# Last sweep: later placement of two row turns on the tensor engine, and alternating result buffers for the output stores

A Trainium2 kernel in raw Bass, reviewed for correctness before it was run.

## The reference

~~~python
import numpy as np
import jax
import jax.numpy as jnp
def _softmax(x, axis=-1):
    return jax.nn.softmax(x, axis=axis)
def _gelu(x):
    return jax.nn.gelu(x, approximate=True)
def _silu(x):
    return jax.nn.silu(x)
def _sigmoid(x):
    return jax.nn.sigmoid(x)
def _layernorm(x, axis=-1, eps=1e-05):
    m = jnp.mean(x, axis=axis, keepdims=True)
    v = jnp.var(x, axis=axis, keepdims=True)
    return (x - m) / jnp.sqrt(v + eps)
def _scatter_add(tgt, idx, src, axis=0):
    return tgt.at[idx].add(src)
def _segment_sum(src, seg, n):
    return jax.ops.segment_sum(src, seg, n)
kernel_name = 'mk_adj_resnorm_d2_adj_r2_2e3fe5'
def setup_inputs(seed: int=0):
    np.random.seed(seed)
    _w = jnp.asarray
    def _rec_inputs():
        import jax
        import jax.numpy as jnp
        _gk = jax.random.key(seed)
        x = 0.0001732 + 1 * jax.random.normal(jax.random.fold_in(_gk, 1), (5120, 64), jnp.float32)
        _w = (1.0 + jnp.arange(5120, dtype=jnp.float32)) ** (-0.5)
        _w = _w / _w.mean()
        _pij = jnp.clip(0.003125 * _w[:, None] * _w[None, :], 0.0, 1.0)
        _a = jax.random.uniform(jax.random.fold_in(_gk, 2), (5120, 5120)) < _pij
        _af = _a.astype(jnp.float32)
        _af = _af * jax.random.uniform(jax.random.fold_in(_gk, 3), (5120, 5120), jnp.float32, 0.05, 0.02)
        adj = _af
        return (x, adj)
    x, adj = _rec_inputs()
    def _L0_gnn_setup():
        import jax, jax.numpy as jnp
        import numpy as np
        N_USERS = 2048
        N_ITEMS = 3072
        EMB = 64
        LN_EPS = 1e-05
        key = jax.random.key(seed)
        ks = jax.random.split(key, 10)
        N = N_USERS + N_ITEMS
        ego = jax.random.normal(ks[0], (N, EMB), jnp.float32)
        adj = (jax.random.uniform(ks[1], (N, N), jnp.float32) < 0.01).astype(jnp.float32) * 0.02
        xav = float(np.sqrt(6.0 / (EMB + EMB)))
        W_u = jax.random.uniform(ks[2], (EMB, EMB), jnp.float32, -xav, xav)
        W_i = jax.random.uniform(ks[3], (EMB, EMB), jnp.float32, -xav, xav)
        diag_u = jax.random.uniform(ks[4], (N_USERS,), jnp.float32, 0.99, 1.01)
        diag_i = jax.random.uniform(ks[5], (N_ITEMS,), jnp.float32, 0.99, 1.01)
        par_u = jax.random.uniform(ks[6], (2,), jnp.float32, 0.0, 0.99)
        par_i = jax.random.uniform(ks[7], (2,), jnp.float32, 0.0, 0.99)
        ln_gamma = jnp.ones((EMB,), jnp.float32)
        ln_beta = jnp.zeros((EMB,), jnp.float32)
        return {'ego_embeddings': ego, 'adj': adj, 'W_u': W_u, 'diag_u': diag_u, 'par_u': par_u, 'W_i': W_i, 'diag_i': diag_i, 'par_i': par_i, 'ln_gamma': ln_gamma, 'ln_beta': ln_beta}
    _L0_gnn_all = _L0_gnn_setup()
    _L0_gnn_in = {k: v for k, v in _L0_gnn_all.items() if k in ('W_u', 'diag_u', 'par_u', 'W_i', 'diag_i', 'par_i', 'ln_gamma', 'ln_beta')}
    del _L0_gnn_all
    def _L1_gnn_setup():
        import jax, jax.numpy as jnp
        import numpy as np
        N, F_IN, F_OUT, K = (8192, 64, 64, 3)
        key = jax.random.key(seed)
        k1, k2, k3, k4 = jax.random.split(key, 4)
        x = jax.random.normal(k1, (N, F_IN), dtype=jnp.float32)
        L_tilde = jax.random.normal(k2, (N, N), dtype=jnp.float32) / np.float32(np.sqrt(N))
        stdv = 1.0 / np.sqrt(F_OUT)
        weights = jax.random.uniform(k3, (K + 1, F_IN, F_OUT), dtype=jnp.float32, minval=-stdv, maxval=stdv)
        bias = jax.random.uniform(k4, (F_OUT,), dtype=jnp.float32, minval=-stdv, maxval=stdv)
        return {'x': x, 'L_tilde': L_tilde, 'weights': weights, 'bias': bias}
    _L1_gnn_all = _L1_gnn_setup()
    _L1_gnn_in = {k: v for k, v in _L1_gnn_all.items() if k in ('weights', 'bias')}
    del _L1_gnn_all
    return {'x': x, 'adj': adj, 'L0_gnn_W_u': _L0_gnn_in['W_u'], 'L0_gnn_diag_u': _L0_gnn_in['diag_u'], 'L0_gnn_par_u': _L0_gnn_in['par_u'], 'L0_gnn_W_i': _L0_gnn_in['W_i'], 'L0_gnn_diag_i': _L0_gnn_in['diag_i'], 'L0_gnn_par_i': _L0_gnn_in['par_i'], 'L0_gnn_ln_gamma': _L0_gnn_in['ln_gamma'], 'L0_gnn_ln_beta': _L0_gnn_in['ln_beta'], 'L1_gnn_weights': _L1_gnn_in['weights'], 'L1_gnn_bias': _L1_gnn_in['bias']}
def reference(x, adj, L0_gnn_W_u, L0_gnn_diag_u, L0_gnn_par_u, L0_gnn_W_i, L0_gnn_diag_i, L0_gnn_par_i, L0_gnn_ln_gamma, L0_gnn_ln_beta, L1_gnn_weights, L1_gnn_bias):
    import jax
    import jax.numpy as jnp
    def _L0_gnn_ref(ego_embeddings, adj, W_u, diag_u, par_u, W_i, diag_i, par_i, ln_gamma, ln_beta):
        import jax, jax.numpy as jnp
        import numpy as np
        N_USERS = 2048
        N_ITEMS = 3072
        EMB = 64
        LN_EPS = 1e-05
        nu = diag_u.shape[0]
        res = ego_embeddings
        ego_u = ego_embeddings[:nu]
        ego_i = ego_embeddings[nu:]
        u = par_u[0] * par_u[1] * (diag_u[:, None] * ego_u @ W_u) + ego_u
        i = par_i[0] * par_i[1] * (diag_i[:, None] * ego_i @ W_i) + ego_i
        e = jnp.concatenate([u, i], axis=0)
        h = adj @ (adj.T @ e)
        mu = jnp.mean(h, axis=-1, keepdims=True)
        var = jnp.var(h, axis=-1, keepdims=True)
        out = (h - mu) * jax.lax.rsqrt(var + LN_EPS) * ln_gamma + ln_beta + res
        return out
    def _L1_gnn_ref(x, L_tilde, weights, bias):
        import jax, jax.numpy as jnp
        import numpy as np
        N, F_IN, F_OUT, K = (8192, 64, 64, 3)
        T_prev = x
        out = T_prev @ weights[0]
        T_curr = L_tilde @ x
        out = out + T_curr @ weights[1]
        for k in range(2, K + 1):
            T_next = 2.0 * (L_tilde @ T_curr) - T_prev
            out = out + T_next @ weights[k]
            T_prev, T_curr = (T_curr, T_next)
        return out + bias
    x = _layernorm(x + _L0_gnn_ref(x, adj, L0_gnn_W_u, L0_gnn_diag_u, L0_gnn_par_u, L0_gnn_W_i, L0_gnn_diag_i, L0_gnn_par_i, L0_gnn_ln_gamma, L0_gnn_ln_beta), axis=-1)
    x = _layernorm(x + _L1_gnn_ref(x, adj, L1_gnn_weights, L1_gnn_bias), axis=-1)
    return x
_drawn_inputs = setup_inputs
def setup_inputs(seed=0):
    import zlib
    import numpy as np
    out = dict(_drawn_inputs(seed))
    spreads = {'L0_gnn_ln_gamma': (1.0, 0.2), 'L0_gnn_ln_beta': (0.0, 0.1)}
    factors = {'L0_gnn_diag_u': 8.0, 'L0_gnn_W_i': 6.07, 'L0_gnn_diag_i': 8.0}
    for name, (base, spread) in spreads.items():
        noise = np.random.default_rng([zlib.crc32(name.encode()), seed]).standard_normal(out[name].shape)
        drawn = base * np.exp(spread * noise) if base else spread * noise
        out[name] = jnp.asarray(drawn.astype(out[name].dtype))
    for name, factor in factors.items():
        out[name] = (out[name] * factor).astype(out[name].dtype)
    return out
~~~

## The kernel before

This version passed the check below.

~~~python
import numpy as np
import concourse.bass as bass
import concourse.mybir as mybir
from concourse.alu_op_type import AluOpType as ALU
F32 = mybir.dt.float32
ACT = mybir.ActivationFunctionType
N, D = 5120, 64
USERS = 2048
P = 128
BLK = 512
SUB = BLK // P
NB = N // BLK
TILES = N // P
FUSED = 5
PLAIN = NB - FUSED
RING = NB
EPS = 1e-5
LO, HI = slice(0, D), slice(D, 2 * D)
def unit_of(s, i):
    return NB * s + (i if s % 2 == 0 else NB - 1 - i)
def row_of(u):
    return u // NB, (u % NB if (u // NB) % 2 == 0 else NB - 1 - u % NB)
UNITS = 4 * NB
def row_blocks(s, i):
    if s == 0 and i < PLAIN:
        return ([("single", j, LO, -1) for j in range(i, PLAIN)]
                + [("pair", j, None, unit_of(0, j)) for j in range(i)])
    if s == 0:
        return [("pair", j, None, unit_of(0, j)) for j in range(PLAIN)]
    if s == 1:
        return ([("single", j, HI, unit_of(0, j)) for j in range(min(PLAIN, i), i + 1)]
                + [("pair", j, None, unit_of(1, j)) for j in range(NB - 1, i, -1)])
    if s == 2:
        return ([("single", i, LO, unit_of(1, i))]
                + [("pair", j, None, unit_of(2, j)) for j in range(i)])
    js = list(range(NB - 1, i - 1, -1))
    if i in (NB - 2, NB - 3):
        js.reverse()
    return [("single", j, HI, unit_of(2, j)) for j in js]
AHEAD = {NB: [(NB, 0), (NB, 1), (NB, 2), (NB + 1, 0), (NB + 1, 1), (NB + 1, 2)],
         2 * NB: [(2 * NB + 1, 0), (2 * NB + 2, 0)],
         3 * NB: [(3 * NB + 1, 0), (3 * NB + 2, 0), (3 * NB + 2, 1)]}
EARLY = [block for blocks in AHEAD.values() for block in blocks]
def sweep_order():
    for u in range(UNITS):
        row = row_blocks(*row_of(u))
        own = [m for m in range(len(row)) if (u, m) not in EARLY]
        work = [("block", *block) for block in AHEAD.get(u, [])]
        at_once = not work and row[own[0]][3] == u - 1
        work += [("block", u, m) for m in own]
        work.insert(0 if at_once else 1, ("turn", u, 0))
        yield from work
def has(kind, u):
    return any(b[0] == kind for b in row_blocks(*row_of(u)))
def stays(j):
    return j == NB - 1
def dve_sums(u):
    return row_of(u) != (3, 0)
def act_sums(u):
    s, i = row_of(u)
    return s > 0 or i >= PLAIN
def act_saves(u):
    return row_of(u)[0] < 3 and has("pair", u)
def upto(flag, u):
    return sum(flag(v) for v in range(u + 1))
def both(u):
    return has("single", u) and has("pair", u)
def projection(u):
    return u - NB
def projections_in(u):
    if u == 2 * NB:
        return [u - 2, u - 1]
    return [u - 2] if NB <= u - 2 < 2 * NB - 2 else []
LANES = 2
LEFT = tuple(range(FUSED - 1, PLAIN))
COLS = NB
ALL_PLAIN = NB * (FUSED - 1)
ALL_OUT = 1 + LANES * (FUSED - 1)
LAST_H = (("left", 1), ("left", 3), ("left", 5), ("left", 7), ("left", 9),
          (0, 1), (0, 2), (0, 3), (1, 1), (2, 1))
assert len(LEFT) == 1 and len(LAST_H) == NB
ALL_H = FUSED * NB
def by_pe(b):
    return b % 2 == 1
def by_pe_first(b):
    return b % 4 != 0
PE_FIRST = sum(by_pe_first(b) for b in range(NB))
ALL_BY_PE = PE_FIRST + NB // 2 * (FUSED - 1)
def h_before(i):
    return ZEROED + (FUSED - 1) * NB + i + 1
ZEROED = 2
class Steps:
    def __init__(self, eng, sem):
        self.eng, self.sem, self.base, self.n = eng, sem, 0, 0
    def link(self, ins):
        self.n += 1
        ins.then_inc(self.sem, 1)
        self.eng.wait_ge(self.sem, self.base + self.n)
def build(nc, a_nat, a_tr, x, xT, diag, rows, weights, out):
    from contextlib import ExitStack
    ctx = ExitStack()
    with ctx:
        def sb(name, shape):
            return ctx.enter_context(nc.sbuf_tensor(name, shape, F32))
        def sem(name):
            return ctx.enter_context(nc.semaphore(name))
        ring = sb("ring", [P, RING, SUB, BLK])
        kept = sb("kept", [P, NB, SUB, BLK])
        ops = sb("ops", [P, TILES, 2 * D])
        acc = sb("acc", [P, TILES, D])
        save = sb("save", [P, NB, BLK])
        sums = sb("sums", [P, 2, BLK])
        tmp = sb("tmp", [P, SUB, D])
        work = sb("work", [P, SUB, D])
        pfused = sb("pfused", [P, SUB, D])
        result = pfused
        feat = sb("feat", [P, BLK])
        ident = sb("ident", [P, P])
        w_pair = sb("w_pair", [P, 2 * D])
        w_z = sb("w_z", [P, 2 * D])
        w_w = sb("w_w", [P, 2 * D])
        rows_sb = sb("rows_sb", [P, 3 * D + 4])
        gamma_sb, beta_sb, bias_sb = (rows_sb[:, n * D:(n + 1) * D] for n in range(3))
        par_sb = rows_sb[:, 3 * D:]
        diag_sb, coef = sb("diag_sb", [P, TILES]), sb("coef", [P, 2])
        stats, mv = sb("stats", [P, SUB, 6]), sb("mv", [P, SUB, 2])
        veps, rstd, minus_half = sb("veps", [P, SUB]), sb("rstd", [P, SUB]), sb("minus_half", [P, SUB])
        xT_sb = save[:, 0:NB // 2, :].rearrange("p b c -> p (b c)")
        w_in = feat[:, 0:8 * D]
        w_ui, w_ii, w10_in, w32_in, w22_in, w33_in = (w_in[:, a * D:b * D] for a, b in (
            (0, 2), (2, 4), (4, 5), (5, 6), (6, 7), (7, 8)))
        bank = [ctx.enter_context(nc.psum_tensor(f"bank{n}", [P, BLK], F32)) for n in range(8)]
        PAIR_BANK, TURN_BANK, PROJ_BANK = 4, 6, 7
        COL_BANK = 3
        def single_bank_of(u):
            return (u + 2) % 4
        loaded = [sem(f"loaded{n}") for n in range(RING)]
        xT_in = [sem(f"xT_in{n}") for n in range(2)]
        x_in = [sem(f"x_in{n}") for n in range(2)]
        inputs_in = sem("inputs_in")
        weights_ready = sem("weights_ready")
        const_step = sem("const_step")
        xw_done = sem("xw_done")
        e_ready = sem("e_ready")
        plain_used = sem("plain_used")
        fused_done = sem("fused_done")
        slice_turned = sem("slice_turned")
        slice_kept = sem("slice_kept")
        block_kept = sem("block_kept")
        col_out = sem("col_out")
        col_turned = sem("col_turned")
        col_ready = sem("col_ready")
        h_done = sem("h_done")
        h_saved = sem("h_saved")
        blocks_used = sem("blocks_used")
        singles_done = sem("singles_done")
        row_done = sem("row_done")
        sum_a, sum_d = sem("sum_a"), sem("sum_d")
        saved = sem("saved")
        row_turned = sem("row_turned")
        row_ready = sem("row_ready")
        pair_turned = sem("pair_turned")
        feat_ready = sem("feat_ready")
        proj_done = sem("proj_done")
        proj_used = sem("proj_used")
        var_ready, rstd_ready = sem("var_ready"), sem("rstd_ready")
        dve_step = sem("dve_step")
        result_ready = sem("result_ready")
        stored = sem("stored")
        block = ctx.enter_context(nc.Block())
        INPUTS = 3
        NORMS = 3 * NB
        GROUPS = TILES // SUB // 2
        def group_bank(g):
            return 1 + g
        def slot_of(b, lane):
            return (LANES * b + lane) % RING
        def loads_of(q, b, lane):
            return 1 + LANES * NB // RING * (q - 1) + (LANES * b + lane) // RING + 1
        def plain_count(q, b):
            return NB * (q - 1) + b + 1
        def turned_before(q, b):
            return (PE_FIRST if by_pe(b) else NB - PE_FIRST) + NB // 2 * (q - 1) + b // 2
        def turned_before_first(b):
            return sum(by_pe_first(n) == by_pe_first(b) for n in range(b))
        def turned_count(q, lane):
            return LANES * q + lane
        PARTS = (slice(0, SUB), slice(SUB, TILES // 2))
        x_half = x.rearrange("p (h t) d -> p h t d", h=2)
        acc_half = acc[:, :, :].rearrange("p (h t) d -> p h t d", h=2)
        @block.sync
        def _(sp):
            def load(slot, src):
                sp.dma_start(ring[:, slot], src).then_inc(loaded[slot], 16)
            def wait_used(q, m):
                b, lane = m // LANES, m % LANES
                if lane:
                    sp.wait_ge(plain_used, plain_count(q, b))
                elif by_pe(b):
                    sp.wait_ge(slice_turned, SUB * (turned_before(q, b) + 1))
                else:
                    sp.wait_ge(block_kept, turned_before(q, b) + 1)
            def half_turn(q, half):
                for m in range(RING * half, RING * half + RING):
                    b, lane = m // LANES, m % LANES
                    if half:
                        wait_used(q, m - RING)
                    elif isinstance(q, int):
                        if by_pe_first(m):
                            sp.wait_ge(slice_turned, SUB * (turned_before_first(m) + 1))
                        else:
                            sp.wait_ge(block_kept, turned_before_first(m) + 1)
                            sp.wait_ge(slice_turned, SUB * (turned_before_first(m + 1) + 1))
                    else:
                        wait_used(q - 1, m + RING)
                    col = (q + PLAIN, q - 1)[lane]
                    load(slot_of(b, lane), a_nat[bass.ds(col * NB + b, 1)].rearrange("o p c -> p (o c)")
                         .rearrange("p (a c) -> p a c", a=SUB))
            sp.dma_start(w_in, weights).then_inc(inputs_in, 16)
            sp.dma_start(diag_sb[:, :], diag).then_inc(inputs_in, 16)
            sp.dma_start(rows_sb[:, :], rows.partition_broadcast(P)).then_inc(inputs_in, 16)
            for n, part in enumerate(PARTS):
                nodes = slice(part.start * P, part.stop * P)
                sp.dma_start(xT_sb[:, nodes], xT[:, nodes]).then_inc(xT_in[n], 16)
                sp.dma_start(acc_half[:, :, part], x_half[:, :, part]).then_inc(x_in[n], 16)
                for b in ((0,) if n == 0 else range(1, NB)):
                    load(b, a_nat[PLAIN * NB + b].rearrange("p (a c) -> p a c", a=SUB))
            half_turn(1, 0)
            with sp.Fori(1, FUSED - 1) as q:
                half_turn(q, 1)
                half_turn(q + 1, 0)
            half_turn(FUSED - 1, 1)
            for col in LEFT:
                for b in range(NB):
                    wait_used(FUSED - 1, LANES * NB - RING + b)
                    load(b, a_nat[col * NB + b].rearrange("p (a c) -> p a c", a=SUB))
            gone = []
            counted = 0
            for what, u, m in sweep_order():
                i, row = row_of(u)[1], row_blocks(*row_of(u))
                j = row[m][1]
                if what == "turn" or stays(j):
                    continue
                n = len(gone)
                if n < RING:
                    sp.wait_ge(plain_used, ALL_PLAIN + n + 1)
                else:
                    sp.wait_ge(*gone[n - RING])
                load(n % RING, a_tr[i * NB + j].rearrange("p (a c) -> p a c", a=SUB))
                if m == len(row) - 1:
                    gone.append((row_done, u + 1))
                elif both(u) and row[m][0] == "single" and row[m + 1][0] == "pair":
                    gone.append((singles_done, upto(both, u)))
                else:
                    counted += 1
                    gone.append((blocks_used, counted))
        @block.tensor
        def _(pe):
            def single(into, lhs, rhs, first=True, last=True):
                for a in range(SUB):
                    ins = nc.tensor.matmul(bank[into][LO if a % 2 == 0 else HI, :], lhs(a), rhs(a),
                                           start=first and a < 2, stop=last and a >= 2)
                return ins
            def transposes(into, src):
                for a in range(SUB):
                    ins = nc.tensor.transpose(bank[into][:, a * P:(a + 1) * P], src(a), ident[:, :])
                return ins
            pe.wait_ge(inputs_in, 16 * INPUTS)
            def x_products(groups):
                for g in groups:
                    if g < 2:
                        pe.wait_ge(xT_in[g], 16)
                    for a in range(SUB):
                        t = SUB * g + a
                        ins = nc.tensor.matmul(bank[group_bank(g)][:, a * P:(a + 1) * P],
                                               xT_sb[:, t * P:(t + 1) * P], w_ui if t * P < USERS else w_ii,
                                               start=True, stop=True)
                    ins.then_inc(xw_done, 1)
            x_products(range(1))
            def column_block(b, slot, at, into):
                pe.wait_ge(loaded[slot], at)
                return single(into, lambda a: ops[:, SUB * b + a, HI], lambda a: ring[:, slot, a, :],
                              b == 0, b == NB - 1)
            def turn_column(count, lane, first=False):
                pe.wait_ge(col_out, count)
                if not first:
                    pe.wait_ge(col_ready, count - 1)
                transposes(COL_BANK, lambda a: sums[:, lane, a * P:(a + 1) * P]).then_inc(col_turned, 1)
            def add_h(q, b, into=PAIR_BANK):
                if b == 0:
                    pe.wait_ge(col_ready, turned_count(q + 1, 0) - 1)
                    pe.wait_ge(slice_kept, SUB * turned_before(q + 1, 1))
                if b in (0, NB - 2):
                    pe.wait_ge(block_kept, turned_before(q + 1, 0) - (1 if b == 0 else 0))
                pe.wait_ge(h_saved, ZEROED + NB * q + b - 1)
                single(into + b % 2, lambda a: pfused[:, a, :],
                       lambda a: kept[:, b, a, :]).then_inc(h_done, 1)
            def turn_block(b, slot, before, slices, first):
                for k in slices:
                    if not (first and before + k < 2):
                        pe.wait_ge(slice_kept, before + k - 1)
                    transposes(TURN_BANK + k % 2, lambda a: ring[:, slot, a, k * P:(k + 1) * P]
                               ).then_inc(slice_turned, 1)
            for b in range(NB):
                if b < GROUPS:
                    pe.wait_ge(e_ready, 2 * b + 1)
                elif b == GROUPS:
                    pe.wait_ge(e_ready, 2 * GROUPS)
                if b == 1:
                    pe.wait_ge(const_step, 3)
                ins = column_block(b, b, 16, 0)
                if b == NB - 1:
                    ins.then_inc(fused_done, 1)
                if b and by_pe_first(b - 1):
                    turn_block(b - 1, b - 1, SUB * turned_before_first(b - 1), (2, 3), True)
                if b == 0:
                    x_products(range(1, GROUPS))
                if by_pe_first(b):
                    turn_block(b, b, SUB * turned_before_first(b), (0, 1), True)
            turn_block(b, b, SUB * turned_before_first(b), (2, 3), True)
            turn_column(1, 0, first=True)
            def turn(q):
                pe.wait_ge(col_out, turned_count(q, 0) - 1)
                for b in range(NB):
                    for lane in range(LANES):
                        ins = column_block(b, slot_of(b, lane), 16 * loads_of(q, b, lane), lane)
                        if lane:
                            ins.then_inc(plain_used, 1)
                        elif b == NB - 1:
                            ins.then_inc(fused_done, 1)
                        if b and lane == 0:
                            add_h(q - 1, b - 1)
                        if b and by_pe(b - 1):
                            turn_block(b - 1, slot_of(b - 1, 0), SUB * turned_before(q, b - 1),
                                       (2 * lane, 2 * lane + 1), False)
                add_h(q - 1, NB - 1)
                turn_column(turned_count(q, 0), 0)
                turn_block(NB - 1, slot_of(NB - 1, 0), SUB * turned_before(q, NB - 1), range(SUB), False)
                turn_column(turned_count(q, 1), 1)
            with pe.Fori(1, FUSED) as q:
                turn(q)
            pe.wait_ge(col_out, ALL_OUT)
            for b in range(NB):
                column_block(b, b, 16 * loads_of(FUSED, 0, 0), 0).then_inc(plain_used, 1)
                if ("left", b) in LAST_H:
                    add_h(FUSED - 1, LAST_H.index(("left", b)), TURN_BANK)
            state = {"n": 0, "ready": 0}
            def need_row(u):
                if u + 1 > state["ready"]:
                    pe.wait_ge(row_ready, u + 1)
                    state["ready"] = u + 1
            def turn_last(u):
                if u == 0:
                    return turn_column(COLS, 0)
                v = u - 1
                into = single_bank_of(v)
                pe.wait_ge(sum_d, upto(dve_sums, v))
                if upto(act_sums, v):
                    pe.wait_ge(sum_a, upto(act_sums, v))
                if v < 2 * NB:
                    ins = transposes(into, lambda a: sums[:, v % 2, a * P:(a + 1) * P])
                else:
                    if v == 2 * NB:
                        pe.wait_ge(weights_ready, 2)
                    for a in range(SUB):
                        ins = nc.tensor.matmul(bank[into][:, a * P:(a + 1) * P],
                                               sums[:, v % 2, a * P:(a + 1) * P],
                                               (w_z if v < 3 * NB else w_w)[:, :], start=True, stop=True)
                ins.then_inc(row_turned, 1)
            def project_turn(v):
                w, i = projection(v), row_of(v)[1]
                need_row(v)
                if w:
                    pe.wait_ge(feat_ready, w)
                else:
                    pe.wait_ge(h_saved, ZEROED + ALL_H)
                transposes(TURN_BANK, lambda a: ops[:, SUB * i + a, :]).then_inc(pair_turned, 1)
            def project(v):
                w = projection(v)
                if w == 0:
                    pe.wait_ge(weights_ready, 2)
                pe.wait_ge(feat_ready, w + 1)
                if w:
                    pe.wait_ge(proj_used, w)
                else:
                    pe.wait_ge(h_saved, ZEROED + ALL_H)
                for a in range(SUB):
                    ins = nc.tensor.matmul(bank[PROJ_BANK][:, a * P:(a + 1) * P], feat[:, a * P:(a + 1) * P],
                                           w_pair[:, :], start=True, stop=True)
                ins.then_inc(proj_done, 1)
            begun, project_now = set(), []
            for what, u, m in sweep_order():
                s, i = row_of(u)
                row = row_blocks(s, i)
                if what == "turn":
                    turn_last(u)
                    project_now = projections_in(u)
                    for v in project_now[:-1]:
                        project_turn(v)
                        project(v)
                    if project_now:
                        project_turn(project_now[-1])
                    continue
                kind, j, half, need = row[m]
                singles = [m for m, b in enumerate(row) if b[0] == "single"]
                pairs = [m for m, b in enumerate(row) if b[0] == "pair"]
                if u not in begun:
                    begun.add(u)
                    if u >= 4:
                        need_row(u - 4)
                    elif u == 1:
                        pe.wait_ge(col_ready, COLS)
                    elif u:
                        pe.wait_ge(col_out, COLS)
                if pairs and m == pairs[0]:
                    before = [v for v in range(u) if v % 2 == u % 2 and has("pair", v)]
                    if before:
                        pe.wait_ge(sum_d, upto(dve_sums, before[-1]))
                        pe.wait_ge(saved, upto(act_saves, before[-1]))
                    else:
                        pe.wait_ge(h_saved, ZEROED + (FUSED - 1) * NB)
                if need >= 0:
                    need_row(need)
                if s == 0 and kind == "single":
                    pe.wait_ge(col_ready, COLS - min(LEFT[-1] - j, len(LEFT)))
                if stays(j):
                    block_of = lambda a: kept[:, i, a, :]
                else:
                    slot, times = state["n"] % RING, state["n"] // RING
                    pe.wait_ge(loaded[slot], 16 * (loads_of(FUSED, 0, 0) + times + 1))
                    block_of = lambda a: ring[:, slot, a, :]
                    state["n"] += 1
                if kind == "single":
                    ins = single(single_bank_of(u), lambda a: ops[:, SUB * j + a, half], block_of,
                                 m == singles[0], m == singles[-1])
                else:
                    for a in range(SUB):
                        ins = nc.tensor.matmul(bank[PAIR_BANK + u % 2][:, :], ops[:, SUB * j + a, :],
                                               block_of(a), start=m == pairs[0] and a == 0,
                                               stop=m == pairs[-1] and a == SUB - 1)
                if m == len(row) - 1:
                    ins.then_inc(row_done, 1)
                elif both(u) and m == singles[-1]:
                    ins.then_inc(singles_done, 1)
                elif not stays(j):
                    ins.then_inc(blocks_used, 1)
                if (u, m) in LAST_H:
                    add_h(FUSED - 1, LAST_H.index((u, m)), TURN_BANK)
                if project_now:
                    project(project_now[-1])
                    project_now = []
            turn_last(UNITS)
        @block.scalar
        def _(act):
            def copy(to, src):
                return nc.scalar.activation(to, src, ACT.Copy)
            def column_out(lane, done, at, turned):
                act.wait_ge(done, at)
                if turned is not None:
                    act.wait_ge(col_turned, turned)
                copy(sums[:, lane, :], bank[lane][:, :]).then_inc(col_out, 1)
            def keep(b, before):
                for k in range(SUB):
                    act.wait_ge(slice_turned, before + k + 1)
                    copy(kept[:, b, k, :], bank[TURN_BANK + k % 2][:, :]).then_inc(slice_kept, 1)
            for b in range(NB):
                if b == NB - 1:
                    column_out(0, fused_done, 1, None)
                if by_pe_first(b):
                    keep(b, SUB * turned_before_first(b))
            def turn(q):
                for b in range(NB - 1):
                    if by_pe(b):
                        keep(b, SUB * turned_before(q, b))
                for lane, (done, at) in enumerate(((fused_done, q + 1), (plain_used, plain_count(q, NB - 1)))):
                    column_out(lane, done, at, turned_count(q, 0) - 1)
                keep(NB - 1, SUB * turned_before(q, NB - 1))
            with act.Fori(1, FUSED) as q:
                turn(q)
            column_out(0, plain_used, ALL_PLAIN + NB, ALL_OUT)
            def feats(u):
                for v in projections_in(u):
                    w = projection(v)
                    act.wait_ge(pair_turned, w + 1)
                    if w:
                        act.wait_ge(proj_done, w)
                    copy(feat[:, :], bank[TURN_BANK][:, :]).then_inc(feat_ready, 1)
            def store(v):
                i = row_of(v)[1]
                act.wait_ge(result_ready, v - 3 * NB + 1)
                act.dma_start(out[:, SUB * i:SUB * (i + 1), :], result[:, :, :]).then_inc(stored, 16)
            for u in range(UNITS):
                s, i = row_of(u)
                feats(u)
                if u >= 3 * NB + 2:
                    store(u - 2)
                if both(u):
                    act.wait_ge(singles_done, upto(both, u))
                else:
                    act.wait_ge(row_done, u + 1)
                if u < 2:
                    act.wait_ge(col_turned, COLS)
                else:
                    act.wait_ge(row_turned, u - 1)
                single_bank, pair_bank = bank[single_bank_of(u)], bank[PAIR_BANK + u % 2]
                into = sums[:, u % 2, :]
                if act_sums(u):
                    if s == 0:
                        act.wait_ge(h_saved, h_before(i))
                        ins = copy(into[HI], save[HI, i, :])
                    elif s == 1:
                        ins = copy(into[LO], single_bank[LO, :])
                    elif s == 2:
                        ins = copy(into[HI], single_bank[HI, :])
                    elif i:
                        ins = copy(into[LO], single_bank[LO, :])
                    else:
                        ins = copy(into, single_bank[:, :])
                    ins.then_inc(sum_a, 1)
                if act_saves(u):
                    act.wait_ge(row_done, u + 1)
                    act.wait_ge(sum_d, upto(dve_sums, u))
                    if upto(act_sums, u):
                        act.wait_ge(sum_a, upto(act_sums, u))
                    half = LO if s == 1 else HI
                    copy(save[half, i, :], pair_bank[half, :]).then_inc(saved, 1)
            store(UNITS - 2)
            store(UNITS - 1)
            act.wait_ge(stored, 16 * NB)
        @block.vector
        def _(dve):
            steps = Steps(dve, dve_step)
            link = steps.link
            add = lambda to, a, b: nc.vector.tensor_tensor(to, a, b, ALU.add)
            mul = lambda to, a, b: nc.vector.tensor_tensor(to, a, b, ALU.mult)
            def over_rows(v, n=SUB):
                return v.unsqueeze(1).to_broadcast([P, n, D])
            dve.wait_ge(inputs_in, 16 * INPUTS)
            mul(coef[:, 0:1], par_sb[:, 0:1], par_sb[:, 1:2])
            link(mul(coef[:, 1:2], par_sb[:, 2:3], par_sb[:, 3:4]))
            for n, part in enumerate((diag_sb[:, 0:USERS // P], diag_sb[:, USERS // P:])):
                ins = nc.vector.tensor_scalar(part, part, coef[:, n:n + 1], None, ALU.mult)
            link(ins)
            for g in range(GROUPS):
                if g < 2:
                    dve.wait_ge(x_in[g], 16)
                dve.wait_ge(xw_done, g + 1)
                for n in range(2):
                    at = SUB * (g + GROUPS * n)
                    part = slice(at, at + SUB)
                    product = bank[group_bank(g)][:, :].rearrange("p (a f) -> p a f", f=2 * D)
                    link(mul(work[:, :, :], product[:, :, (LO, HI)[n]],
                             diag_sb[:, part].unsqueeze(2).to_broadcast([P, SUB, D])))
                    add(ops[:, part, HI], work[:, :, :], acc[:, part, :]).then_inc(e_ready, 1)
                    dve.wait_ge(e_ready, 2 * g + n + 1)
            def halves(n):
                v = bank[n][:, :].rearrange("p (a f) -> p a f", f=2 * D)
                return v[:, :, LO], v[:, :, HI]
            def fold_column(count, col, fused):
                dve.wait_ge(col_turned, count)
                low, high = halves(COL_BANK)
                link(nc.vector.tensor_copy(tmp[:, :, :], high))
                if fused:
                    add(pfused[:, :, :], low, tmp[:, :, :])
                add(ops[:, bass.ds(SUB * col, SUB), LO], low, tmp[:, :, :]).then_inc(col_ready, 1)
                dve.wait_ge(col_ready, count)
            def save_h(q, b, source=PAIR_BANK):
                dve.wait_ge(h_done, NB * q + b + 1)
                dve.wait_ge(h_saved, ZEROED + NB * q + b)
                add(save[:, b, :], bank[source + b % 2][:, :], save[:, b, :]).then_inc(h_saved, 1)
            def turn_squares(b, slot, loads, rows):
                src = ring[:, slot].rearrange("p a (k c) -> p a k c", c=P)
                dst = kept[:, b].rearrange("p k (a c) -> p a k c", c=P)
                dve.wait_ge(loaded[slot], 16 * loads)
                for r in rows:
                    for c in range(P // 32):
                        part_r, part_c = slice(32 * r, 32 * r + 32), slice(32 * c, 32 * c + 32)
                        ins = nc.vector.transpose(dst[part_c, :, :, part_r], src[part_r, :, :, part_c])
                return ins
            def start_squares(q, b, rows=(0, 1)):
                turn_squares(b, slot_of(b, 0), loads_of(q, b, 0), rows)
            def finish_squares(q, b, rows=(2, 3)):
                dve.wait_ge(plain_used, plain_count(q, b))
                turn_squares(b, slot_of(b, 0), loads_of(q, b, 0), rows).then_inc(block_kept, 1)
            last = max(b for b in range(NB) if not by_pe_first(b))
            for b in range(NB):
                if not by_pe_first(b):
                    turn_squares(b, b, 1, (0, 1))
                    if b == last:
                        fold_column(1, PLAIN, True)
                    turn_squares(b, b, 1, (2, 3)).then_inc(block_kept, 1)
            def turn(q):
                for b in range(NB):
                    if b:
                        save_h(q - 1, b - 1)
                    if b % 2:
                        start_squares(q, b - 1, (0, 1) if b < NB - 1 else (0,))
                    elif b:
                        finish_squares(q, b - 2)
                save_h(q - 1, NB - 1)
                fold_column(turned_count(q, 0), PLAIN + q, True)
                fold_column(turned_count(q, 1), q - 1, False)
                finish_squares(q, NB - 2, (1, 2, 3))
            done, per = steps.n, LANES
            with dve.Fori(1, FUSED) as q:
                steps.base, steps.n = done + per * (q - 1), 0
                turn(q)
                assert steps.n == per
            steps.base, steps.n = 0, done + per * (FUSED - 1)
            nc.vector.scalar_tensor_tensor(acc[:, :, :], acc[:, :, :], 2.0, over_rows(beta_sb, TILES),
                                           ALU.mult, ALU.add).then_inc(weights_ready, 1)
            dve.wait_ge(const_step, 3)
            for half in (LO, HI):
                nc.vector.tensor_tensor(w_pair[:, half], w10_in, w32_in, ALU.subtract)
                nc.vector.tensor_scalar(w_w[:, half], w33_in, 2.0, None, ALU.mult)
            nc.vector.tensor_scalar(w_z[:, HI], w22_in, 2.0, None, ALU.mult)
            add(w_z[:, LO], ident[:, LO], ident[:, HI]).then_inc(weights_ready, 1)
            for b in range(NB):
                if LAST_H[b][0] == "left":
                    save_h(FUSED - 1, b, TURN_BANK)
            fold_column(COLS, LEFT[0], False)
            dve.wait_ge(weights_ready, 1)
            norms = 0
            def norm(to, src):
                nonlocal norms
                norms += 1
                for a in range(SUB):
                    ins = nc.vector.bn_stats(stats[:, a, :], src[:, a, :])
                link(ins)
                for a in range(SUB):
                    ins = nc.vector.bn_aggr(mv[:, a, :], stats[:, a, :])
                link(ins)
                nc.vector.tensor_scalar(veps[:, :], mv[:, :, 1], EPS, None, ALU.add).then_inc(var_ready, 1)
                dve.wait_ge(rstd_ready, norms)
                for a in range(SUB):
                    ins = nc.vector.tensor_scalar(to[:, a, :], src[:, a, :], mv[:, a, 0:1], rstd[:, a:a + 1],
                                                  ALU.subtract, ALU.mult)
                return ins
            def use_projection(v):
                w, i = projection(v), row_of(v)[1]
                rows = slice(SUB * i, SUB * (i + 1))
                dve.wait_ge(proj_done, w + 1)
                link(add(acc[:, rows, :], halves(PROJ_BANK)[0], over_rows(bias_sb)))
                add(acc[:, rows, :], acc[:, rows, :], ops[:, rows, HI]).then_inc(proj_used, 1)
                dve.wait_ge(proj_used, w + 1)
            for u in range(UNITS):
                s, i = row_of(u)
                rows = slice(SUB * i, SUB * (i + 1))
                for b in range(NB):
                    if LAST_H[b][0] == u:
                        save_h(FUSED - 1, b, TURN_BANK)
                if both(u):
                    dve.wait_ge(singles_done, upto(both, u))
                else:
                    dve.wait_ge(row_done, u + 1)
                if u < 2:
                    dve.wait_ge(col_turned, COLS)
                else:
                    dve.wait_ge(row_turned, u - 1)
                single_bank, pair_bank = bank[single_bank_of(u)], bank[PAIR_BANK + u % 2]
                into = sums[:, u % 2, :]
                if dve_sums(u):
                    end = (LO, HI, LO, HI)[s]
                    part = slice(0, P) if s == 0 and i < PLAIN else end
                    if s == 0:
                        dve.wait_ge(h_saved, h_before(i))
                        found = True
                        first = pair_bank[LO, :] if i >= PLAIN else single_bank[:, :]
                    else:
                        found = (s == 1 and i > 0) or (s == 2 and i < NB - 1) or s == 3
                        first = single_bank[part, :]
                        if found:
                            dve.wait_ge(saved, upto(act_saves, unit_of(s - 1, i)))
                    if found:
                        ins = add(into[part], first, save[part, i, :])
                    else:
                        ins = nc.vector.tensor_copy(into[part], first)
                    if both(u):
                        link(ins)
                        dve.wait_ge(row_done, u + 1)
                        ins = add(into[end], pair_bank[end, :], into[end])
                    ins.then_inc(sum_d, 1)
                dve.wait_ge(row_turned, u + 1)
                low, high = halves(single_bank_of(u))
                t0, sum_of = ops[:, rows, HI], acc[:, rows, :]
                if s < 2:
                    link(nc.vector.tensor_copy(tmp[:, :, :], high))
                if s == 0:
                    v = work[:, :, :]
                    link(add(v, low, tmp[:, :, :]))
                    link(norm(v, v))
                    link(mul(v, v, over_rows(gamma_sb)))
                    link(add(v, v, sum_of))
                    norm(t0, v).then_inc(row_ready, 1)
                elif s == 1:
                    add(ops[:, rows, LO], low, tmp[:, :, :]).then_inc(row_ready, 1)
                elif s == 2:
                    add(sum_of, high, sum_of)
                    nc.vector.scalar_tensor_tensor(t0, low, 2.0, t0, ALU.mult, ALU.subtract
                                                   ).then_inc(row_ready, 1)
                else:
                    add(work[:, :, :], high, sum_of).then_inc(row_ready, 1)
                    if u > 3 * NB:
                        dve.wait_ge(stored, 16 * (u - 3 * NB))
                dve.wait_ge(row_ready, u + 1)
                if s == 3:
                    norm(result, work).then_inc(result_ready, 1)
                    dve.wait_ge(result_ready, u - 3 * NB + 1)
                for v in projections_in(u + 1):
                    use_projection(v)
        @block.gpsimd
        def _(pool):
            nc.gpsimd.memset(minus_half[:, :], -0.5).then_inc(const_step, 1)
            nc.gpsimd.memset(ident[:, :], 0.0).then_inc(const_step, 1)
            pool.wait_ge(const_step, 2)
            nc.gpsimd.affine_select(out=ident[:, :], in_=ident[:, :], compare_op=ALU.not_equal, fill=1.0,
                                    base=0, pattern=[[-1, P]], channel_multiplier=1).then_inc(const_step, 1)
            pool.wait_ge(xw_done, GROUPS)
            for part in (slice(0, NB // 2), slice(NB // 2, NB)):
                nc.gpsimd.memset(save[:, part, :], 0.0).then_inc(h_saved, 1)
            with pool.Fori(0, NORMS) as n:
                pool.wait_ge(var_ready, n + 1)
                nc.gpsimd.tensor_tensor(rstd[:, :], veps[:, :], minus_half[:, :], ALU.pow).then_inc(rstd_ready, 1)
def kernel(x, adj, L0_gnn_W_u, L0_gnn_diag_u, L0_gnn_par_u, L0_gnn_W_i, L0_gnn_diag_i, L0_gnn_par_i,
           L0_gnn_ln_gamma, L0_gnn_ln_beta, L1_gnn_weights, L1_gnn_bias):
    import concourse.bacc as bacc
    from concourse.bass_utils import run_bass_kernel_spmd
    nc = bacc.Bacc("TRN2", target_bir_lowering=False, num_devices=1, dynamic_dma_scratch_size=1024)
    lay = np.ascontiguousarray
    x, adj, W_u, W_i, W = (np.asarray(v) for v in (x, adj, L0_gnn_W_u, L0_gnn_W_i, L1_gnn_weights))
    none = np.zeros_like(W_u)
    def blocks(m):
        return lay(m.reshape(NB, SUB, P, NB, BLK).transpose(3, 0, 2, 1, 4)).reshape(NB * NB, P, SUB * BLK)
    def by_partition(v):
        return lay(v.reshape(-1, P).T)
    arrays = {
        "a_nat": blocks(adj), "a_tr": blocks(adj.T),
        "x": lay(x.reshape(TILES, P, D).transpose(1, 0, 2)), "xT": lay(x.reshape(2, N // 2, D).transpose(0, 2, 1)).reshape(P, N // 2),
        "diag": by_partition(np.concatenate([L0_gnn_diag_u, L0_gnn_diag_i])),
        "rows": np.concatenate([L0_gnn_ln_gamma, L0_gnn_ln_beta, L1_gnn_bias, L0_gnn_par_u, L0_gnn_par_i]),
        "weights": lay(np.concatenate([np.concatenate(over) for over in (
            (W_u, none), (none, W_i), (W_i, none), (none, W_i), (W[1], W[0]), (W[3], W[2]), (W[2], W[2]), (W[3], W[3]))], axis=1)),
    }
    t = {name: nc.dram_tensor(name, a.shape, F32, kind="ExternalInput").ap() for name, a in arrays.items()}
    out = nc.dram_tensor("out", (P, TILES, D), F32, kind="ExternalOutput").ap()
    build(nc, t["a_nat"], t["a_tr"], t["x"], t["xT"], t["diag"], t["rows"], t["weights"], out)
    r = run_bass_kernel_spmd(nc, [arrays], core_ids=[0])
    return lay(r.results[0]["out"].transpose(1, 0, 2)).reshape(N, D)
~~~

## The change

In the last sweep the tensor engine used to stop early for the turns of rows 31 and 32, while their sums were still being made. The change puts turn 32 after two blocks of row 33 and turn 33 after all of that row's blocks, so that matmuls fill the wait. It also alternates the normalised output between `pfused` and `tmp`, both idle by then. The vector engine can then normalise one row while the previous row's store is still moving, and it waits only for the store from two rows back.

~~~diff
--- before.py
+++ after.py
@@ -47,9 +47,13 @@
         own = [m for m in range(len(row)) if (u, m) not in EARLY]
         work = [("block", *block) for block in AHEAD.get(u, [])]
         at_once = not work and row[own[0]][3] == u - 1
         work += [("block", u, m) for m in own]
-        work.insert(0 if at_once else 1, ("turn", u, 0))
+        if u == 3 * NB + 3:
+            work.insert(2, ("turn", u - 1, 0))
+            work.append(("turn", u, 0))
+        elif u != 3 * NB + 2:
+            work.insert(0 if at_once else 1, ("turn", u, 0))
         yield from work
 def has(kind, u):
     return any(b[0] == kind for b in row_blocks(*row_of(u)))
 def stays(j):
@@ -112,9 +116,9 @@
         sums = sb("sums", [P, 2, BLK])
         tmp = sb("tmp", [P, SUB, D])
         work = sb("work", [P, SUB, D])
         pfused = sb("pfused", [P, SUB, D])
-        result = pfused
+        result = (pfused, tmp)
         feat = sb("feat", [P, BLK])
         ident = sb("ident", [P, P])
         w_pair = sb("w_pair", [P, 2 * D])
         w_z = sb("w_z", [P, 2 * D])
@@ -487,9 +491,9 @@
                     copy(feat[:, :], bank[TURN_BANK][:, :]).then_inc(feat_ready, 1)
             def store(v):
                 i = row_of(v)[1]
                 act.wait_ge(result_ready, v - 3 * NB + 1)
-                act.dma_start(out[:, SUB * i:SUB * (i + 1), :], result[:, :, :]).then_inc(stored, 16)
+                act.dma_start(out[:, SUB * i:SUB * (i + 1), :], result[v % 2][:, :, :]).then_inc(stored, 16)
             for u in range(UNITS):
                 s, i = row_of(u)
                 feats(u)
                 if u >= 3 * NB + 2:
@@ -699,13 +703,13 @@
                     nc.vector.scalar_tensor_tensor(t0, low, 2.0, t0, ALU.mult, ALU.subtract
                                                    ).then_inc(row_ready, 1)
                 else:
                     add(work[:, :, :], high, sum_of).then_inc(row_ready, 1)
-                    if u > 3 * NB:
-                        dve.wait_ge(stored, 16 * (u - 3 * NB))
+                    if u > 3 * NB + 1:
+                        dve.wait_ge(stored, 16 * (u - 3 * NB - 1))
                 dve.wait_ge(row_ready, u + 1)
                 if s == 3:
-                    norm(result, work).then_inc(result_ready, 1)
+                    norm(result[u % 2], work).then_inc(result_ready, 1)
                     dve.wait_ge(result_ready, u - 3 * NB + 1)
                 for v in projections_in(u + 1):
                     use_projection(v)
         @block.gpsimd
~~~

## The check

The check is the build for the chip, then a run in the instruction-level simulator with its race detector on. The run must end, and the outputs must be finite and agree with the reference within bounds. The ways it can end:

A. it passes
B. a data race: two accesses to the same memory (SBUF, PSUM or DRAM) that nothing orders, a PSUM bank conflict among them
C. a semaphore race: a wait that different increments can meet, or an increment or clear that is not ordered with a wait and can change what the wait sees
D. deadlock or hang: instructions wait on each other for ever, whether the build finds the cycle, the simulator stops, or the run times out
E. NaN or inf turns up in an output or on the way
F. wrong values: finite, but they differ from the reference by more than the check allows
G. a read of memory that was never written or still holds another tile's data, or an access out of bounds
H. the build refuses the kernel: no space, an operand or instruction that the hardware rules do not allow, or a check of the builder such as low-precision accumulation
I. the chip stops the program with an error

## The review, before the run

**Sweep order.** NB = 10, so the special cases are u = 32 and u = 33.
- Unit 30 yields (31,0), turn 30, (32,0), (32,1), (30,0). Unit 31 yields (31,1), turn 31.
- Unit 32 now yields only (32,2). Unit 33 yields (33,0), (33,1), turn 32, (33,2), (33,3), turn 33.
- Each turn still occurs once and in rising order, so `row_turned` equals k after turn k.
- Block order is unchanged. The SP ring slots, `gone`, `blocks_used` and the `row_done` order are therefore unchanged. `projections_in(32)` and `projections_in(33)` are empty.

**Deadlock.**
- (33,0) needs `need_row(29)`, which turn 30 feeds. (34,0) needs `need_row(30)`, which turn 31 feeds.
- DVE at u = 31 waits for `row_turned` 32. Before turn 32 the PE needs only loads, row 29, and the sums of unit 31.
- Turn 33 needs the sums of unit 32. DVE and ACT make these after `row_turned` 31 and `row_done` 33, both already issued.
- ACT's `store(31)` waits for `result_ready` 2, which needs turn 32 and not turn 33. No cycle was found.

**PSUM and `sums`.**
- Turn 32 writes bank 1 and reads `sums[:, 1]`. Turn 33 writes bank 2 and reads `sums[:, 0]`. Row 33 accumulates in bank 3 and row 34 in bank 0.
- The `sum_d`/`sum_a` waits precede each turn, `row_turned >= u-1` guards the rewrite of `sums`, and `need_row(u - 4)` guards the bank. Safe.

**Buffers.**
- `tmp` has the shape of `pfused`, and its last use as scratch is in sweep 1 on DVE. The PE's last read of `pfused` is `add_h` at (2,1), long before. No shape, space or uninitialised-read problem.
- The numerics are the same operations.

**`stored`, the place that deserves the least trust.** Every output DMA increments this one semaphore by 16.
- In the old code, DVE waited for `16 * (u - 3 * NB)` before writing the next result. Store k+1 could not issue until store k had fully landed, because its `result_ready` lay behind that wait. Only one store was ever in flight.
- Now the guard is `if u > 3 * NB + 1` with `16 * (u - 3 * NB - 1)`. Unit 31 writes `tmp` without waiting for `stored` and raises `result_ready` to 2.
- ACT issues `store(30)` at u = 32. At u = 33 it issues `store(31)` after `result_ready >= 2`. Between the two it waits only on `row_done` 33 and `row_turned` 31, and never on `stored`.
- DVE at u = 32 then waits for `stored >= 16`, meaning that `store(30)` has released `pfused`. Nothing orders the issue of `store(31)` after that wait or after the completion of `store(30)`.
- Both DMAs may be in flight, so 16 can be made of, for example, 10 increments from `store(30)` and 6 from `store(31)`. The wait does not identify which store finished.
- The same holds at every later unit. At u = 39 the wait is for 128, while `store(37)` and `store(38)` can overlap.

Both stores issue from ACT, but that does not help. The Trainium skill's "DMA: Bandwidth & Descriptors" page says completion is not FIFO per issuing engine. It also says two in-flight DMAs sharing a semaphore can satisfy an intermediate threshold early, and it calls for one semaphore per in-flight slot.

The rest of the kernel follows that rule. It has `loaded` per slot and two semaphores each for `xT_in` and `x_in`. `inputs_in` is waited on only at its full total, as is the final `stored, 16 * NB`.

In practice a row may take longer than a store, so the values could come out right. An ordering check does not rely on that. The consequence would be `norm(result[0], work)` overwriting `pfused` during `store(30)`, so a data-race report is the second possibility. A pass needs a checker that treats same-queue DMAs as completing in order. Two `stored` semaphores, one per buffer, would close the hole.

Chances: A 0.14, B 0.10, C 0.70, D 0.02, E 0.005, F 0.015, G 0.01, H 0.005, I 0.005.

Forecast: C

## The result

The version failed with a semaphore race.

~~~text
SemaphoreRace: DVE (I-4658) waits for semaphore $145 stored >= 16, which can be met by Activation (I-3440) (incremented it to 16) and also by Activation (I-3445) (incremented it to 32): on hardware the wait may pass after either.
~~~

## The repair

A later version passed the same check. Against the failing version:

~~~diff
--- before.py
+++ after.py
@@ -170,7 +170,7 @@
         var_ready, rstd_ready = sem("var_ready"), sem("rstd_ready")
         dve_step = sem("dve_step")
         result_ready = sem("result_ready")
-        stored = sem("stored")
+        stored = [sem(f"stored{n}") for n in range(2)]
         block = ctx.enter_context(nc.Block())
         INPUTS = 3
         NORMS = 3 * NB
@@ -492,7 +492,7 @@
             def store(v):
                 i = row_of(v)[1]
                 act.wait_ge(result_ready, v - 3 * NB + 1)
-                act.dma_start(out[:, SUB * i:SUB * (i + 1), :], result[v % 2][:, :, :]).then_inc(stored, 16)
+                act.dma_start(out[:, SUB * i:SUB * (i + 1), :], result[v % 2][:, :, :]).then_inc(stored[v % 2], 16)
             for u in range(UNITS):
                 s, i = row_of(u)
                 feats(u)
@@ -530,7 +530,8 @@
                     copy(save[half, i, :], pair_bank[half, :]).then_inc(saved, 1)
             store(UNITS - 2)
             store(UNITS - 1)
-            act.wait_ge(stored, 16 * NB)
+            for n in range(2):
+                act.wait_ge(stored[n], 16 * NB // 2)
         @block.vector
         def _(dve):
             steps = Steps(dve, dve_step)
@@ -705,7 +706,7 @@
                 else:
                     add(work[:, :, :], high, sum_of).then_inc(row_ready, 1)
                     if u > 3 * NB + 1:
-                        dve.wait_ge(stored, 16 * (u - 3 * NB - 1))
+                        dve.wait_ge(stored[u % 2], 16 * ((u - 3 * NB) // 2))
                 dve.wait_ge(row_ready, u + 1)
                 if s == 3:
                     norm(result[u % 2], work).then_inc(result_ready, 1)
~~~

## Why

**The fault.** The change lets two output stores be in flight, but both still count on the single semaphore `stored`. The lines are `norm(result[u % 2], work).then_inc(result_ready, 1)`, the looser guard `if u > 3 * NB + 1:` with `dve.wait_ge(stored, 16 * (u - 3 * NB - 1))`, and the unchanged `.then_inc(stored, 16)` in `store`.

NB is 10, so the last sweep is units 30 to 39. In the old code DVE at u = 31 waited for `stored` 16 before it wrote `result` and raised `result_ready` to 2. ACT needs that 2 to issue `store(31)`, so `store(31)` always began after `store(30)` had landed. The same chain held at each later unit.

**Order of events in the failing version.**
- DVE at u = 30 raises `result_ready` to 1, and ACT issues `store(30)` at the head of its trip for u = 32. It takes `stored` from 0 to 16.
- DVE at u = 31 skips the guard, since 31 is not above 31. It writes `tmp` and raises `result_ready` to 2.
- ACT, on its trip for u = 33, issues `store(31)` after its wait for `result_ready` 2. Between the two stores ACT waits on `row_done` and `row_turned`, never on `stored`. This store takes the count to 32.
- DVE at u = 32 waits for `stored >= 16 * (32 - 31)`, which is 16.

No line orders the issue of `store(31)` after that wait, and none orders it after the completion of `store(30)`. The wait for 16 can therefore be met by either store's increments.

That is the message: a DVE wait for `stored >= 16`, met by an Activation instruction that took the count to 16 and also by one that took it to 32. Only the u = 32 trip waits for 16. The first and second increments of `stored` in the code are `store(30)` and `store(31)`. The same pattern recurs up to u = 39, which waits for 128 while `store(38)` may be in flight. The tool names only one wait.

**What the repair does.** It makes `stored` a list of two and gives each result buffer its own count: `.then_inc(stored[v % 2], 16)`. DVE waits with `dve.wait_ge(stored[u % 2], 16 * ((u - 3 * NB) // 2))`.
- At u = 32 that is `stored[0] >= 16`, which only `store(30)` can meet.
- At u = 33 it is `stored[1] >= 16`, from `store(31)`. At u = 39 it is `stored[1] >= 64`, from stores 31, 33, 35 and 37.
- `store(32)` needs `result_ready` 3, which DVE raises after its wait on `stored[0]`. So each semaphore again has at most one store in flight.

This cures the fault and does not merely silence the report. The wait now identifies the store that releases the buffer about to be written, and the overlap of two stores remains. The final loop, `act.wait_ge(stored[n], 16 * NB // 2)`, waits for 80 on each. That matches five stores per buffer and follows from the split.

**What the repair keeps.** The moved turns in `sweep_order`, the pair `result = (pfused, tmp)` and the guard `u > 3 * NB + 1` are untouched by the repair, and the repaired version passes with them. The looser guard is part of the fault only together with the shared count; the moved turns have nothing to do with it. The turn order changes timing, but it neither adds nor removes an order between the two stores and the wait.

**Not settled.** No run shows whether the wait ever passed early or whether any value was wrong. No run of the result-buffer change without the turn change is shown. By the code it would leave the same gap.

## On a chip

It could do harm on a chip: the Trainium skill's "DMA: Bandwidth & Descriptors" page says that each engine's completion adds to the count separately, and that two in-flight DMAs on one semaphore can meet a threshold before the earlier one has landed. DVE could then write unit 32's result into `pfused` while `store(30)` is still reading it. The window is narrowed by `norm`, which runs its statistics before it writes the result; its size is not known, and nothing shown ran on a chip.

## The review in hindsight

The review forecast C and named the cause that the tool reported. The deciding step was comparing the old and new guards by what they implied for ACT: the old wait sat in front of `result_ready`, so "Only one store was ever in flight", while the new code at u = 31 raises `result_ready` to 2 without touching `stored`. It then listed what ACT waits on between the two stores and found no `stored` among them.

It also pinned the wait to u = 32 and the value to 16, which is the wait in the message. The remedy it gave, two `stored` semaphores with one per buffer, is the repair that passed.

Its closing of the other suspicions also agrees with the repaired run, which keeps the turn order and the `tmp` buffer and passes.

## What to carry to other kernels

When a change goes from one buffer to two for outgoing DMAs, check whether the old wait also kept only one DMA in flight on its semaphore. If two can now be in flight, an intermediate threshold on a shared count does not say which one finished, even when one engine issues both. Give each buffer its own semaphore, recompute every wait per buffer, including the final total, and check that a buffer's next DMA cannot be issued before the wait for its previous one.
